# A change to a kernel

A Trainium2 kernel in raw Bass. Each change is traced through the code before it is run; then its result is given, and at the end why.

## The inputs

The reference program's inputs, by name, type and shape:

~~~text
x: float32 [32, 64, 128]
ctx_768: float32 [32, 64, 96]
L0_attn_key_param_tokens: float32 [512, 128]
L0_attn_value_param_tokens: float32 [512, 128]
L0_xattn_Wq: float32 [128, 1024]
L0_xattn_Wk: float32 [96, 1024]
L0_xattn_Wv: float32 [96, 1024]
L0_xattn_Wo: float32 [1024, 128]
L0_xattn_bo: float32 [128]
L0_ffn_W1: float32 [8, 128, 512]
L0_ffn_b1: float32 [8, 512]
L0_ffn_W2: float32 [8, 512, 128]
L0_ffn_b2: float32 [8, 128]
L0_ffn_Wr: float32 [128, 8]
L0_ffn_br: float32 [8]
~~~

## The kernel

This version passes the check below. Parts that the changes do not touch are left out, as marked.

~~~python
import math
from contextlib import ExitStack
import concourse.bass as bass
from concourse import mybir
ALU = mybir.AluOpType
ACT = mybir.ActivationFunctionType
F32 = mybir.dt.float32
F32R = mybir.dt.float32r
BF16 = mybir.dt.bfloat16
I32 = mybir.dt.int32
U32 = mybir.dt.uint32
AX = mybir.AxisListType
P = 128
EPS = 1e-5
def build_program(nc, x, ctx, key, value, wq, wk, wv, wo, bo, w1, b1, w2, b2, wr, br, out):
    B, L, D = x.shape
    C = ctx.shape[2]
    S = key.shape[0]
    INNER = wq.shape[1]
    DH = 64
    H = INNER // DH
    HP = H // 2
    E, _, F = w1.shape
    T = B * L
    NT = T // P
    SC = S // P
    FC = F // P
    NB = T // 512
    CB = T // 256
    assert D == P and L == DH and H * DH == INNER and T % 512 == 0
    U = 6
    TILES = -(-(NT + E - 1) // U) * U
    ROUNDS = TILES // U
    REGION = T + P
    SPARE = TILES - NT
    PADS = 3
    ROW = D + 4
    GATE, TOKEN = D, D + 1
    EW = F + FC + D
    SCALE = 1.0 / 8.0
# ... lines 41 to 43 left out
    routed = nc.dram_tensor("routed_rows", [E * REGION + SPARE * P, ROW], F32).ap()
    es = ExitStack()
    with es:
        def sb(name, shape, dt=F32):
            return es.enter_context(nc.sbuf_tensor(name, shape, dt))
        def pb(name, shape):
            return es.enter_context(nc.psum_tensor(name, shape, F32))
        def sem(name):
            return es.enter_context(nc.semaphore(name))
        ident = sb("ident", [P, P])
        ones = sb("ones", [P, 1])
        ones_b = sb("ones_b", [P, P], BF16)
        before_b = sb("before_b", [P, P], BF16)
        minus_half = sb("minus_half", [P, 4])
        eps = sb("eps", [P, 4])
        table_in = sb("table_in", [P, 1])
        expert_no = sb("expert_no", [P, E])
        region_base = sb("region_base", [P, E])
# ... lines 62 to 67 left out
        br_all = sb("br_all", [P, E])
        wr_sb = sb("wr_sb", [P, E])
# ... lines 70 to 79 left out
        x1b_all = sb("x1b_all", [P, NT, D])
# ... lines 81 to 108 left out
        ctxt = sb("ctxt", [C, 2, 256])
# ... lines 110 to 118 left out
        pt_sb = sb("pt_sb", [P, HP, P])
        r2 = sb("r2", [P, D])
# ... lines 121 to 125 left out
        x2t = sb("x2t", [P, P])
        lg = sb("lg", [P, E])
# ... lines 128 to 133 left out
        oh_b = sb("oh_b", [P, E], BF16)
        seen_b = sb("seen_b", [P, E], BF16)
        place = sb("place", [P, E])
# ... lines 137 to 152 left out
        pad_at = sb("pad_at", [1, E], I32)
        taken = [0]
        def part(*shape):
            size = math.prod(shape)
            at, taken[0] = taken[0], taken[0] + size
            assert taken[0] <= 2 * H * 256
            flat = kf[:, at:at + size]
            if len(shape) == 1:
                return flat
            if len(shape) == 2:
                return flat.rearrange("p (a n) -> p a n", n=shape[1])
            return flat.rearrange("p (a c n) -> p a c n", c=shape[1], n=shape[2])
        xs = part(U, ROW)
        token = part(U, 1)
        ew = part(U, EW)
        xst = part(2, P)
        ht = part(2, FC, P)
        yb = part(2, D)
        r3 = part(2, D)
        st3 = part(2, 6)
        mv3 = part(2, 2)
        rs3 = part(2, 1)
        ve3 = part(1)
        ot = part(U, D)
        b01 = pb("b01", [P, 1024])
        b23 = pb("b23", [P, 1024])
# ... lines 179 to 181 left out
        b7 = pb("b7", [P, 512])
        bank = [b01[:, 0:512], b01[:, 512:1024], b23[:, 0:512], b23[:, 512:1024],
                b4[:, :], b5[:, :], b6[:, :], b7[:, :]]
        sc_bank = (bank[2], bank[3], bank[0])
        s_ps = b01[:, :].rearrange("p (h k) -> p h k", k=L)
        pt_ps = b23[:, :].rearrange("p (c q) -> p c q", q=P)
        key_in_ok, value_in_ok, ctx_in_ok = sem("key_in_ok"), sem("value_in_ok"), [sem("ctx_in_ok0"), sem("ctx_in_ok1")]
# ... lines 189 to 202 left out
        kz_ps, kz_ok = sem("kz_ps"), sem("kz_ok")
# ... lines 204 to 207 left out
        r2_ok, st2_ok, mv2_ok, ve2_ok, rs2_ok, x2_ok = (sem("r2_ok"), sem("st2_ok"), sem("mv2_ok"), sem("ve2_ok"),
                                                          sem("rs2_ok"), sem("x2_ok"))
        x2t_ps, x2t_ok, lg_ps, lg_ok, lmax_ok, lidx_ok, lidf_ok, oh_ok, ld_ok, lsum_ok = (
            sem("x2t_ps"), sem("x2t_ok"), sem("lg_ps"), sem("lg_ok"), sem("lmax_ok"), sem("lidx_ok"),
            sem("lidf_ok"), sem("oh_ok"), sem("ld_ok"), sem("lsum_ok"))
        rank_ps, place_ok, seen_up, placed_ok, placed2, row_ok, pos_ok = (
            sem("rank_ps"), sem("place_ok"), sem("seen_up"), sem("placed_ok"), sem("placed2"), sem("row_ok"), sem("pos_ok"))
        scat_ok = [sem("scat_ok0"), sem("scat_ok1")]
        count_ps, tab, table_ok = sem("count_ps"), sem("tab"), sem("table_ok")
# ... lines 217 to 220 left out
        yb_ok, r3_ok, st3_ok, mv3_ok, ve3_ok, rs3_ok, o3_ok = (sem("yb_ok"), sem("r3_ok"), sem("st3_ok"),
                                                                 sem("mv3_ok"), sem("ve3_ok"), sem("rs3_ok"), sem("o3_ok"))
        token_ok = sem("token_ok")
        out_ok = [sem(f"out_ok{n}") for n in range(U)]
        CONSTS = 12
        def wait(eng, s, n):
            if not isinstance(n, int) or n > 0:
                eng.wait_ge(s, n)
        def waits_apart(eng, *waits):
            counts = [n if isinstance(n, int) else eng.to_reg(n) for _, n in waits]
            eng.wait_ge(const_ok, 1)
            for (s, _), n in zip(waits, counts):
                wait(eng, s, n)
        def tiles(eng, slot):
            for u in range(U):
                slot(0, u)
            with eng.Fori(1, ROUNDS - 1) as i:
                for u in range(U):
                    slot(i, u)
            for u in range(U):
                slot(ROUNDS - 1, u)
        def ahead(i, u, n):
            if isinstance(i, int) and U * i + u + n >= TILES:
                return None
            return i + (u + n) // U, (u + n) % U
        block = es.enter_context(nc.Block())
        @block.sync
        def _(sp):
            sp.dma_start(key_in[:, :, :], key.rearrange("(c p) d -> p c d", p=P)).then_inc(key_in_ok, 16)
            for n in range(NB):
                sp.dma_start(x_in[:, n, :, :], xf[512 * n:512 * (n + 1), :].rearrange("(c p) d -> p c d", p=P)
                             ).then_inc(x_in_ok[n], 16)
                if n == 0:
                    sp.dma_start(value_in[:, :, :], value.rearrange("(c p) d -> p c d", p=P)).then_inc(value_in_ok, 16)
            sp.dma_start(bo_all[:, :], bo.partition_broadcast(P)).then_inc(small_in_ok, 16)
            sp.dma_start(br_all[:, :], br.partition_broadcast(P)).then_inc(small_in_ok, 16)
            sp.dma_start(wr_sb[:, :], wr).then_inc(small_in_ok, 16)
            sp.dma_start(b1_in[:, :], b1.rearrange("e (c p) -> (e c) p", p=P)).then_inc(small_in_ok, 16)
            sp.dma_start(wq_in, wq).then_inc(wqk_in_ok, 16)
            sp.dma_start(wk_in, wk).then_inc(wqk_in_ok, 16)
            sp.dma_start(wv_in, wv).then_inc(wvo_in_ok, 16)
            sp.dma_start(wo_in, wo.rearrange("(c p) n -> p c n", p=P)).then_inc(wvo_in_ok, 16)
            for n in range(2):
                sp.dma_start(ctx_in[:, n, :, :], cf[256 * n:256 * (n + 1), :].rearrange("(c p) d -> p c d", p=P)
                             ).then_inc(ctx_in_ok[n], 16)
            sp.dma_start(ew_all[:, :, 0:F], w1.rearrange("e d f -> d e f")).then_inc(experts_in_ok, 16)
            sp.dma_start(ew_all[:, :, F + FC:EW], b2.partition_broadcast(P)).then_inc(experts_in_ok, 16)
            sp.dma_start(w2_all[:, :, :, :], w2.rearrange("e (c p) d -> p e c d", p=P)).then_inc(experts_in_ok, 16)
            sp.wait_ge(const_ok, CONSTS)
            for n in range(SPARE):
                sp.dma_start(routed[E * REGION + P * n:E * REGION + P * (n + 1), :], pad_row[:, 0, :]
                             ).then_inc(spare_ok, 16)
            def ctx_load(n, slot):
                sp.wait_ge(ctxt_ps, n - 1)
                sp.dma_start(ctx_in[:, slot, :, :],
                             cf[bass.ds(n * 256, 256), :].rearrange("(c p) d -> p c d", p=P)
                             ).then_inc(ctx_in_ok[slot], 16)
            with sp.Fori(0, (CB - 2) // 2) as i:
                ctx_load(2 * i + 2, 0)
                ctx_load(2 * i + 3, 1)
            sp.wait_ge(pad_at_ok, 1)
            for e in range(E):
                at = sp.value_load(pad_at[0:1, e:e + 1], min_val=e * REGION, max_val=e * REGION + T + P - PADS * P)
                sp.dma_start(routed[bass.ds(at, PADS * P), :].rearrange("(c p) r -> p c r", p=P), pad_row[:, :, :]
                             ).then_inc(pad_ok, 16)
            sp.wait_ge(table_ok, 1)
            sp.wait_ge(spare_ok, 16 * SPARE)
            for n in range(2):
                sp.wait_ge(scat_ok[n], 16 * (NT // 2))
            def tile_load(i, u):
                wait(sp, token_ok, U * i + u - U + 1)
                at = sp.value_load(row_of[0:1, bass.ds(U * i + u, 1)], min_val=0,
                                   max_val=E * REGION + (SPARE - 1) * P)
                sp.dma_start(xs[:, u, :], routed[bass.ds(at, P), :]).then_inc(xs_ok[u], 16)
            tiles(sp, tile_load)
            for u in range(U):
                sp.wait_ge(out_ok[u], 16 * ROUNDS)
        @block.gpsimd
        def _(pl):
            g = nc.gpsimd
            g.memset(ident[:, :], 0.0).then_inc(const_ok, 1)
            pl.wait_ge(const_ok, 1)
            g.affine_select(out=ident[:, :], in_=ident[:, :], compare_op=ALU.not_equal, fill=1.0, base=0,
                            pattern=[[-1, P]], channel_multiplier=1).then_inc(const_ok, 1)
            g.memset(ones[:, :], 1.0).then_inc(const_ok, 1)
            g.memset(minus_half[:, :], -0.5).then_inc(const_ok, 1)
            g.memset(ones_b[:, :], 1.0).then_inc(const_ok, 1)
            g.memset(pad_row[:, :, :], 0.0).then_inc(const_ok, 1)
            pl.wait_ge(const_ok, 6)
            g.affine_select(out=before_b[:, :], in_=ones_b[:, :], compare_op=ALU.is_gt, fill=0.0, base=0,
                            pattern=[[1, P]], channel_multiplier=-1).then_inc(const_ok, 1)
            g.iota(pad_row[:, :, TOKEN].bitcast(I32), [[0, PADS]], base=2 * T, channel_multiplier=0
                   ).then_inc(const_ok, 1)
            g.iota(token_no[:, :], [[P, NT]], base=0, channel_multiplier=1).then_inc(const_ok, 1)
            g.iota(expert_no[:, :], [[1, E]], base=0, channel_multiplier=0,
                   allow_small_or_imprecise_dtypes=True).then_inc(const_ok, 1)
# ... lines 317 to 331 left out
            def norm_inverses(n):
                pl.wait_ge(ssv_ok, n + 1)
                wait(pl, r1_ok, n)
                g.tensor_tensor(inv[:, :], ssv[:, :], minus_half[:, :], ALU.pow).then_inc(inv_ok, 1)
            def scales1(n):
                pl.wait_ge(mv1_ok, n + 1)
                g.tensor_tensor(ve1[:, :], mv1[:, :, 1], eps[:, :], ALU.add).then_inc(ve1_ok, 1)
                pl.wait_ge(ve1_ok, n + 1)
                wait(pl, x1_ok, n)
                g.tensor_tensor(rs1[:, :], ve1[:, :], minus_half[:, :], ALU.pow).then_inc(rs1_ok, 1)
            def add_bias(n):
                pl.wait_ge(x1_ok, n + 1)
                g.tensor_tensor(x1b_all[:, 4 * n:4 * n + 4, :], x1[:, n % 2, :, :],
                                bo_all[:, :].unsqueeze(1).broadcast_to([P, 4, D]), ALU.add).then_inc(x1b_ok, 1)
# ... lines 346 to 351 left out
            def x1t_copy(p, s):
                wait(pl, s_ready, p - 1)
                src = x1t_all[:, P * p:P * (p + 1)] if isinstance(p, int) else x1t_all[:, bass.ds(p * P, P)]
                g.tensor_copy(x1t[:, s % 2, :], src).then_inc(x1t_ok, 1)
            def rstd(p):
                pl.wait_ge(mv2_ok, p + 1)
                g.tensor_tensor(ve2[:, :], mv2[:, 1:2], eps[:, 0:1], ALU.add).then_inc(ve2_ok, 1)
                pl.wait_ge(ve2_ok, p + 1)
                g.tensor_tensor(rs2[:, :], ve2[:, :], minus_half[:, 0:1], ALU.pow).then_inc(rs2_ok, 1)
# ... lines 361 to 368 left out
            def slot(p, s, last=False):
                if not (isinstance(p, int) and p == 0):
                    scatter(p - 1, s - 1)
                rstd(p)
                if not (last and s >= 2):
                    x1t_copy(p + 2, s)
# ... lines 375 to 384 left out
            scatter(NT - 1, 1)
            def scatter_out(i, u):
                waits_apart(pl, (o3_ok, U * i + u + 1))
                g.indirect_dma_start(out=of,
                                     out_offset=bass.IndirectOffsetOnAxis(ap=token[:, u, :].bitcast(U32), axis=0),
                                     in_=ot[:, u, :], in_offset=None, bounds_check=last_token,
                                     oob_is_err=False).then_inc(out_ok[u], 16)
            def slot(i, u):
                if not (isinstance(i, int) and U * i + u == 0):
                    scatter_out(*((i, u - 1) if u else (i - 1, U - 1)))
                pl.wait_ge(mv3_ok, U * i + u + 1)
                wait(pl, o3_ok, U * i + u - 1)
                g.tensor_tensor(ve3[:, :], mv3[:, u % 2, 1:2], eps[:, 0:1], ALU.add).then_inc(ve3_ok, 1)
                pl.wait_ge(ve3_ok, U * i + u + 1)
                g.tensor_tensor(rs3[:, u % 2, :], ve3[:, :], minus_half[:, 0:1], ALU.pow).then_inc(rs3_ok, 1)
            tiles(pl, slot)
            scatter_out(ROUNDS - 1, U - 1)
        @block.tensor
        def _(pe):
            mm = nc.tensor.matmul
# ... lines 405 to 409 left out
            def x_transposes(n):
                pe.wait_ge(x_in_ok[n], 16)
                wait(pe, x_lo_ok, n)
                for c in range(4):
                    t = nc.tensor.transpose(bank[1][:, P * c:P * (c + 1)], x_in[:, n, c, :], ident[:, :])
                t.then_inc(xt_ps, 1)
# ... lines 416 to 431 left out
            def square_sums(n):
                pe.wait_ge(sqsum_ok, 3 * (n + 1))
                wait(pe, ssv_ok, n)
                for t in range(4):
                    m = mm(bank[6][:, t:t + 1], ss_sb[:, n % 2, P * t:P * (t + 1)], ones[:, :], start=True, stop=True)
                m.then_inc(ss_ps, 1)
# ... lines 438 to 447 left out
            def x1_transposes(n):
                pe.wait_ge(x1_ok, n + 1)
                wait(pe, x1t_all_ok, n)
                for c in range(4):
                    t = nc.tensor.transpose(bank[7][:, P * c:P * (c + 1)], x1[:, n % 2, c, :], ident[:, :])
                t.then_inc(x1t_ps, 1)
# ... lines 454 to 495 left out
            def ctx_transposes(n, slot, p=None):
                pe.wait_ge(ctx_in_ok[slot], 8 * (n - slot) + 16)
                wait(pe, ctxt_ok, n)
                if p is None:
                    pe.wait_ge(x1t_all_ok, NB - 1)
                else:
                    wait(pe, place_ok, p)
                for c in range(2):
                    t = nc.tensor.transpose(bank[7][0:C, P * c:P * (c + 1)], ctx_in[:, slot, c, :], ident[:, :])
                t.then_inc(ctxt_ps, 1)
            def keys(n, q, i):
                if i == 0:
                    pe.wait_ge(ctxt_lo_ok, n + 1)
                wait(pe, kz_ok, 16 * n + i - 1)
                for c in range(2):
                    h = 2 * i + c
                    o = bank[4 + i % 2][:, 256 * c:256 * (c + 1)]
                    ah, al = a_hi[:, h % 2, h // 2, :], a_lo[:, h % 2, h // 2, :]
                    mm(o, ah, ctxt_hi[:, q, :], start=True, stop=False)
                    mm(o, ah, ctxt_lo[:, q, :], start=False, stop=False)
                    m = mm(o, al, ctxt_hi[:, q, :], start=False, stop=True)
                m.then_inc(kz_ps, 1)
            def values(n, q, i):
                pair, b, half = i // 4, i // 2 % 2, i % 2
                wait(pe, kz_ok, 16 * n + 8 + i - 1)
                at = P * pair + L * b
                for h2 in range(2):
                    m = mm(bank[4 + i % 2][DH * h2:DH * (h2 + 1), :], ctxt[:, q, at:at + L],
                           b_sb[:, h2, 4 * half:4 * half + 4, :].rearrange("c a d -> c (a d)"), start=True, stop=True)
                m.then_inc(kz_ps, 1)
            def cross_scores(p, s):
                q, j = s // 2 % 2, s % 2
                pe.wait_ge(x1t_ok, p + 1)
                wait(pe, sub_ok, p)
                pe.wait_ge(kz_ok, 8 * (p - j) + 8)
                for half in range(2):
                    for b in range(2):
                        at = P * j + L * b
                        m = mm(bank[half][L * b:L * (b + 1), :].rearrange("q (h k) -> q h k", k=L),
                               x1t[:, s % 2, L * b:L * (b + 1)], kp_all[:, q, 8 * half:8 * half + 8, at:at + L],
                               start=True, stop=True)
                m.then_inc(s_ready, 1)
            def prob_transposes(p):
                pe.wait_ge(pn_ok, p + 1)
                wait(pe, pt_ok, p)
                for c in range(HP):
                    t = nc.tensor.transpose(pt_ps[:, c, :], pn_sb[:, 2 * c:2 * c + 2, :].rearrange("p a k -> p (a k)"),
                                            ident[:, :])
                t.then_inc(pt_ready, 1)
            def attend(p, s):
                q, j = s // 2 % 2, s % 2
                pe.wait_ge(pt_ok, p + 1)
                wait(pe, r2_ok, p)
                pe.wait_ge(kz_ok, 8 * (p - j) + 16)
                for c in range(HP):
                    for b in range(2):
                        m = mm(bank[6][L * b:L * (b + 1), 0:D], pt_sb[:, c, L * b:L * (b + 1)],
                               z_all[:, q, j, b, c, :], start=(c == 0), stop=(c == HP - 1))
                m.then_inc(o2_ps, 1)
            def x2_transpose(p, j, has_ctx):
                pe.wait_ge(x2_ok, p + 1)
                wait(pe, place_ok, p)
                if isinstance(p, int) and p == NT - 2:
                    pe.wait_ge(pad_at_ok, 1)
                if has_ctx is not None:
                    pe.wait_ge(ctxt_ok, has_ctx + 1)
                nc.tensor.transpose(bank[7][:, 0:P], row[:, j, 0:D], ident[:, :]).then_inc(x2t_ps, 1)
            def router_logits(p):
                pe.wait_ge(x2t_ok, p + 1)
                mm(bank[7][:, 256:256 + E], x2t[:, :], wr_sb[:, :], start=True, stop=True).then_inc(lg_ps, 1)
            def ranks(p):
                pe.wait_ge(oh_ok, p + 1)
                wait(pe, seen_up, p)
                o = bank[7][:, 384:384 + E]
                mm(o, before_b[:, :], oh_b[:, :], start=True, stop=False)
                mm(o, ones_b[:, :], seen_b[:, :], start=False, stop=True).then_inc(rank_ps, 1)
            def expert_counts(pairs):
                pe.wait_ge(seen_up, pairs)
                wait(pe, place_ok, pairs)
                mm(bank[7][:, 384:384 + E], ones_b[:, :], seen_b[:, :], start=True, stop=True).then_inc(count_ps, 1)
            def slot(p, s, last=False):
                j = s % 2
                more = not (last and s >= 2)
                n, q = blk(p) + 1, (s // 2 + 1) % 2
                def kz(*groups):
                    if more:
                        for i in groups:
                            (keys, values)[j](n, q, i)
                prob_transposes(p)
                if not (last and s == 3):
                    cross_scores(p + 1, s + 1)
                if not (isinstance(p, int) and p == 0):
                    ranks(p - 1)
                kz(0, 1)
                attend(p, s)
                if last and s == 2:
                    expert_counts(NT - 2)
                kz(2)
                has_ctx = j == 1 and not (last and s >= 1)
                if has_ctx:
                    ctx_transposes(n + 1, (s // 2) % 2, p)
                kz(3, 4, 5)
                x2_transpose(p, j, n + 1 if has_ctx else None)
                kz(6)
                router_logits(p)
                kz(7)
            def blk(p):
                return p // 2 if isinstance(p, int) else blk_of[0]
# ... lines 604 to 621 left out
            for i in range(8):
                keys(0, 0, i)
            pe.wait_ge(b1t_ok, 1)
            cross_scores(0, 0)
            for i in range(8):
                values(0, 0, i)
            for s in range(4):
                slot(s, s)
# ... lines 630 to 637 left out
            def transpose_rows(i, u):
                pe.wait_ge(xs_ok[u], 16 * (i + 1))
                nc.tensor.transpose(bank[u % 2][:, 0:P], xs[:, u, 0:D], ident[:, :]).then_inc(xst_ps, 1)
            def hidden(i, u):
                t = U * i + u
                pe.wait_ge(ew_ok, t + 1)
                pe.wait_ge(xst_ok, t + 1)
                for c in range(FC):
                    m = mm(bank[2 + u % 2][:, P * c:P * (c + 1)], ew[:, u, P * c:P * (c + 1)], xst[:, u % 2, :],
                           start=True, stop=True)
                m.then_inc(h_ps, 1)
# ... lines 649 to 656 left out
            def slot(i, u):
                e = pe.value_load(expert_of[0:1, bass.ds(U * i + u, 1)], min_val=0, max_val=E - 1)
                if ahead(i, u, 2):
                    transpose_rows(*ahead(i, u, 2))
                if ahead(i, u, 1):
                    hidden(*ahead(i, u, 1))
                project(i, u, e)
# ... lines 664 to 670 left out
        def _(act):
            a = nc.scalar.activation
            def split_x(n):
                act.wait_ge(xt_ps, n + 1)
                wait(act, sc_ps, SC * n)
                a(x_hi[:, :], bank[1], ACT.Copy).then_inc(x_hi_ok, 1)
            def gelu(n, c):
                i = SC * n + c
                act.wait_ge(sc_ps, i + 1)
                if c == 0:
                    wait(act, o1_ps, n - 1)
                a(g_sb[:, n % 2, c, :], sc_bank[i % 3], ACT.Gelu).then_inc(gelu_ok, 1)
            def square(n, c):
                act.wait_ge(gelu_ok, SC * n + c + 1)
                wait(act, sqsum_ok, 3 * n)
                a(sq_sb[:, c, :], g_sb[:, n % 2, c, :], ACT.Square).then_inc(sq_ok, 1)
            def x1t_copy(n):
                act.wait_ge(x1t_ps, n + 1)
                a(x1t_all[:, 512 * n:512 * (n + 1)], bank[7], ACT.Copy).then_inc(x1t_all_ok, 1)
# ... lines 690 to 710 left out
            def ab_copy(i):
                act.wait_ge(ab_ps, i + 1)
                half, h2 = i // 2 % 2, i % 2
                src = bank[2 + i % 4][0:C, :].rearrange("c (a d) -> c a d", d=D)
                if i < 4:
                    a(a_hi[:, h2, 4 * half:4 * half + 4, :], src, ACT.Copy).then_inc(a_hi_ok, 1)
                else:
                    a(b_sb[:, h2, 4 * half:4 * half + 4, :], src, ACT.Copy).then_inc(b_ok, 1)
            def ctx_copy(n, slot):
                act.wait_ge(ctxt_ps, n + 1)
                a(ctxt[:, slot, :], bank[7][0:C, 0:256], ACT.Copy).then_inc(ctxt_ok, 1)
            for i in range(4):
                ab_copy(i)
            ctx_copy(0, 0)
            ab_copy(4)
            ab_copy(5)
            ctx_copy(1, 1)
# ... lines 728 to 732 left out
            x1t_copy(NB - 1)
            def kz_copy(n, q, k):
                act.wait_ge(kz_ps, 16 * n + k + 1)
                src = bank[4 + k % 2]
                if k < 8:
                    dst = kp_all[:, q, 2 * k:2 * k + 2, :]
                    src = src.rearrange("p (c t) -> p c t", t=256)
                else:
                    i = k - 8
                    pair, b, half = i // 4, i // 2 % 2, i % 2
                    dst = z_all[:, q, pair, b, 4 * half:4 * half + 4, :]
                    src = src.rearrange("p (c t) -> p c t", t=D)
                a(dst, src, ACT.Copy).then_inc(kz_ok, 1)
            def exps(p):
                act.wait_ge(sub_ok, p + 1)
                wait(act, pn_ok, p)
                a(pe_sb[:, :, :], ps_sb[:, :, :], ACT.Exp, scale=SCALE).then_inc(exp_ok, 1)
            def gate_exp(p):
                act.wait_ge(ld_ok, p + 1)
                wait(act, row_ok, p)
                a(lexp[:, :], ld[:, :], ACT.Exp, accum_out=lsum[:, :]).then_inc(lsum_ok, 1)
            def prob_copy(p):
                act.wait_ge(pt_ready, p + 1)
                a(pt_sb[:, :, :], pt_ps, ACT.Copy).then_inc(pt_ok, 1)
            def x2t_copy(p):
                act.wait_ge(x2t_ps, p + 1)
                a(x2t[:, :], bank[7][:, 0:P], ACT.Copy).then_inc(x2t_ok, 1)
            def slot(p, s, n, last=False):
                j, q = s % 2, (s // 2 + 1) % 2
                def kz(*groups):
                    if not (last and s >= 2):
                        for k in groups:
                            kz_copy(n, q, 8 * j + k)
                prob_copy(p)
                kz(0)
                if not (isinstance(p, int) and p == 0):
                    gate_exp(p - 1)
                kz(1)
                if not (last and s == 3):
                    exps(p + 1)
                kz(2)
                if j == 1 and not (last and s >= 1):
                    ctx_copy(n + 1, (s // 2) % 2)
                kz(3, 4, 5)
                x2t_copy(p)
                kz(6, 7)
            a(table_in[:, :], eps[:, 0:1], ACT.Exp)
            for k in range(16):
                if k == 12:
                    exps(0)
# ... lines 783 to 791 left out
            def transposed_copy(i, u):
                t = U * i + u
                act.wait_ge(xst_ps, t + 1)
                wait(act, h_ps, t - 1)
                a(xst[:, u % 2, :], bank[u % 2][:, 0:P], ACT.Copy).then_inc(xst_ok, 1)
            def gelus(i, u):
                t = U * i + u
                act.wait_ge(h_ps, t + 1)
                wait(act, y_ps, t - 1)
                for c in range(FC):
                    a(ht[:, u % 2, c, :], bank[2 + u % 2][:, P * c:P * (c + 1)], ACT.Gelu,
                      bias=ew[:, u, F + c:F + c + 1]).then_inc(h_ok, 1)
            def slot(i, u):
                if ahead(i, u, 2):
                    transposed_copy(*ahead(i, u, 2))
                if ahead(i, u, 1):
                    gelus(*ahead(i, u, 1))
# ... lines 809 to 814 left out
        def _(dve):
# ... lines 816 to 820 left out
            def split_x(n):
                dve.wait_ge(x_hi_ok, n + 1)
                wait(dve, sc_ps, SC * n)
                v.tensor_tensor(x_lo[:, :], bank[1], x_hi[:, :].bitcast(F32), ALU.subtract).then_inc(x_lo_ok, 1)
            def mean_squares(n):
                dve.wait_ge(ss_ps, n + 1)
                wait(dve, inv_ok, n)
                v.tensor_scalar(ssv[:, :], bank[6][:, 0:4], 1.0 / S, None, ALU.mult).then_inc(ssv_ok, 1)
# ... lines 829 to 886 left out
            def split_ctx(n, slot):
                dve.wait_ge(ctxt_ok, n + 1)
                wait(dve, kz_ps, 16 * (n - 1) - 8)
                v.tensor_copy(ctxt_hi[:, slot, :], ctxt[:, slot, :]).then_inc(ctxt_hi_ok, 1)
                dve.wait_ge(ctxt_hi_ok, n + 1)
                v.tensor_tensor(ctxt_lo[:, slot, :], ctxt[:, slot, :], ctxt_hi[:, slot, :].bitcast(F32), ALU.subtract
                                ).then_inc(ctxt_lo_ok, 1)
            def heads(t):
                return t[:, :].unsqueeze(2).broadcast_to([P, H, L])
            def maxes(p):
                dve.wait_ge(s_ready, p + 1)
                v.reduce_max(smax[:, :], s_ps, AX.X).then_inc(max_ok, 1)
            def subtract_max(p):
                dve.wait_ge(max_ok, p + 1)
                wait(dve, exp_ok, p)
                v.tensor_tensor(ps_sb[:, :, :], s_ps, heads(smax), ALU.subtract).then_inc(sub_ok, 1)
            def sums(p):
                dve.wait_ge(exp_ok, p + 1)
                v.reduce_sum(psum_l[:, :], pe_sb[:, :, :], AX.X).then_inc(sum_ok, 1)
            def normalise(p):
                dve.wait_ge(sum_ok, p + 1)
                v.reciprocal(pinv[:, :], psum_l[:, :]).then_inc(pinv_ok, 1)
                dve.wait_ge(pinv_ok, p + 1)
                wait(dve, pt_ready, p)
                v.tensor_tensor(pn_sb[:, :, :], pe_sb[:, :, :], heads(pinv), ALU.mult).then_inc(pn_ok, 1)
            def at(tensor, p):
                return tensor[:, p, :] if isinstance(p, int) else tensor[:, bass.ds(p, 1), :]
            def stats2(p):
                dve.wait_ge(o2_ps, p + 1)
                v.tensor_tensor(r2[:, :], bank[6][:, 0:D], at(x1b_all, p), ALU.add).then_inc(r2_ok, 1)
                dve.wait_ge(r2_ok, p + 1)
                v.bn_stats(st2[:, :], r2[:, :]).then_inc(st2_ok, 1)
                waits_apart(dve, (x2_ok, p), (st2_ok, p + 1))
                v.bn_aggr(mv2[:, :], st2[:, :]).then_inc(mv2_ok, 1)
            def norm2(p, s):
                dve.wait_ge(rs2_ok, p + 1)
                if not (isinstance(p, int) and p < 2):
                    dve.wait_ge(scat_ok[s % 2], 8 * (p - s % 2))
                v.tensor_scalar(row[:, s % 2, 0:D], r2[:, :], mv2[:, 0:1], rs2[:, :], ALU.subtract, ALU.mult
                                ).then_inc(x2_ok, 1)
            def choose(p):
                dve.wait_ge(lg_ps, p + 1)
                v.tensor_tensor(lg[:, :], bank[7][:, 256:256 + E], br_all[:, :], ALU.add).then_inc(lg_ok, 1)
                waits_apart(dve, (lg_ok, p + 1))
                v.max(lmax[:, :], lg[:, :]).then_inc(lmax_ok, 1)
                waits_apart(dve, (lmax_ok, p + 1))
                v.max_index(lidx[:, :], lmax[:, :], lg[:, :]).then_inc(lidx_ok, 1)
                v.tensor_scalar(ld[:, :], lg[:, :], lmax[:, 0:1], None, ALU.subtract).then_inc(ld_ok, 1)
                dve.wait_ge(lidx_ok, p + 1)
                v.tensor_copy(lidf[:, :], lidx[:, 0:1]).then_inc(lidf_ok, 1)
                dve.wait_ge(lidf_ok, p + 1)
                wait(dve, rank_ps, p)
                v.tensor_scalar(oh_b[:, :], expert_no[:, :], lidf[:, :], None, ALU.is_equal).then_inc(oh_ok, 1)
            def finish_row(p, s):
                dve.wait_ge(rank_ps, p + 1)
                v.tensor_tensor(place[:, :], bank[7][:, 384:384 + E], region_base[:, :], ALU.add
                                ).then_inc(place_ok, 1)
                v.tensor_tensor(seen_b[:, :], seen_b[:, :], oh_b[:, :], ALU.add).then_inc(seen_up, 1)
                dve.wait_ge(place_ok, p + 1)
                v.tensor_tensor(placed[:, :], place[:, :], oh_b[:, :], ALU.mult).then_inc(placed_ok, 1)
                dve.wait_ge(lsum_ok, p + 1)
                v.reciprocal(row[:, s % 2, GATE:GATE + 1], lsum[:, :])
                src = token_no[:, p:p + 1] if isinstance(p, int) else token_no[:, bass.ds(p, 1)]
                v.tensor_copy(row[:, s % 2, TOKEN:TOKEN + 1].bitcast(I32), src).then_inc(row_ok, 1)
                dve.wait_ge(placed_ok, p + 1)
                v.reduce_sum(posf[:, :], placed[:, :], AX.X).then_inc(placed2, 1)
                dve.wait_ge(placed2, p + 1)
                v.tensor_copy(posi[:, s % 2:s % 2 + 1], posf[:, :]).then_inc(pos_ok, 1)
            def slot(p, s, n, last=False):
                more = not (last and s == 3)
                if more:
                    maxes(p + 1)
                    subtract_max(p + 1)
                if not (isinstance(p, int) and p == 0):
                    finish_row(p - 1, (s - 1) % 2)
                stats2(p)
                if last and s == 2:
                    dve.wait_ge(count_ps, 1)
                    v.tensor_tensor(pad_at[:, :], bank[7][0:1, 384:384 + E], region_base[0:1, :], ALU.add
                                    ).then_inc(pad_at_ok, 1)
                if more:
                    sums(p + 1)
                norm2(p, s)
                if more:
                    normalise(p + 1)
                if s % 2 == 1 and not (last and s >= 1):
                    split_ctx(n + 1, (s // 2) % 2)
                choose(p)
# ... lines 975 to 984 left out
                    slot(4 * i + s, s, 2 * i + s // 2 + 1)
            for s in range(4):
                slot(NT - 4 + s, s, (NT - 4 + s) // 2 + 1, last=True)
            finish_row(NT - 1, 1)
            steps = [0]
            def step(ins):
                steps[0] += 1
                ins.then_inc(tab, 1)
                dve.wait_ge(tab, steps[0])
            dve.wait_ge(count_ps, 2)
            dve.wait_ge(seen_ok, 6)
            counts = bank[7][0:1, 384:384 + E]
            step(v.tensor_scalar(n_int[:, :], counts, float(P - 1), None, ALU.add))
            step(v.tensor_scalar(n_sh[:, :], n_int[:, :], 7, None, ALU.logical_shift_right))
            step(v.tensor_copy(tiles_e[:, :], n_sh[:, :]))
# ... lines 1000 to 1010 left out
            step(v.reduce_sum(skip_n[:, :], skip[:, :, :], AX.X))
            v.tensor_tensor(row_of[:, :], skip_n[:, :], tile_row[:, :], ALU.add).then_inc(table_ok, 1)
            dve.wait_ge(table_ok, 1)
            dve.wait_ge(experts_in_ok, 48)
            dve.wait_ge(b1t_ok, 1)
            def expert_load(i, u):
                return dve.value_load(expert_of[0:1, bass.ds(U * i + u, 1)], min_val=0, max_val=E - 1)
            def expert_copy(i, u, e):
                wait(dve, h_ok, FC * (U * i + u - U + 1))
                v.tensor_copy(ew[:, u, :], ew_all[:, bass.ds(e, 1), :]).then_inc(ew_ok, 1)
            def norm3(i, u):
                t = U * i + u
                dve.wait_ge(rs3_ok, t + 1)
                v.tensor_scalar(ot[:, u, :], r3[:, u % 2, :], mv3[:, u % 2, 0:1], rs3[:, u % 2, :],
                                ALU.subtract, ALU.mult).then_inc(o3_ok, 1)
            def scales3(i, u):
                waits_apart(dve, (st3_ok, U * i + u + 1))
                v.bn_aggr(mv3[:, u % 2, :], st3[:, u % 2, :]).then_inc(mv3_ok, 1)
            def slot(i, u):
                t, b = U * i + u, u % 2
                before = None if isinstance(i, int) and t == 0 else ((i, u - 1) if u else (i - 1, U - 1))
                after = ahead(i, u, 4)
                if after:
                    e = expert_load(*after)
                dve.wait_ge(y_ps, t + 1)
                v.tensor_tensor(yb[:, b, :], bank[4 + b][:, 0:D], ew[:, u, F + FC:EW], ALU.add).then_inc(yb_ok, 1)
                if before:
                    scales3(*before)
                if after:
                    expert_copy(*after, e)
                dve.wait_ge(yb_ok, t + 1)
                v.scalar_tensor_tensor(r3[:, b, :], yb[:, b, :], xs[:, u, GATE:GATE + 1], xs[:, u, 0:D],
                                       ALU.mult, ALU.add).then_inc(r3_ok, 1)
                if not (isinstance(i, int) and i == 0):
                    dve.wait_ge(out_ok[u], 16 * i)
                v.tensor_copy(token[:, u, :], xs[:, u, TOKEN:TOKEN + 1]).then_inc(token_ok, 1)
                if before:
                    norm3(*before)
                dve.wait_ge(r3_ok, t + 1)
                v.bn_stats(st3[:, b, :], r3[:, b, :]).then_inc(st3_ok, 1)
            for u in range(4):
                expert_copy(0, u, expert_load(0, u))
            tiles(dve, slot)
            scales3(ROUNDS - 1, U - 1)
            norm3(ROUNDS - 1, U - 1)
_INS = ["x", "ctx_768", "L0_attn_key_param_tokens", "L0_attn_value_param_tokens", "L0_xattn_Wq", "L0_xattn_Wk",
        "L0_xattn_Wv", "L0_xattn_Wo", "L0_xattn_bo", "L0_ffn_W1", "L0_ffn_b1", "L0_ffn_W2", "L0_ffn_b2",
        "L0_ffn_Wr", "L0_ffn_br"]
def kernel(**inputs):
# ... lines 1060 to 1065 left out
    for name in _INS:
        a = np.ascontiguousarray(inputs[name])
        arrays[f"in_{name}"] = a
        args.append(nc.dram_tensor(f"in_{name}", a.shape, mb.dt.from_np(a.dtype), kind="ExternalInput").ap())
    args.append(nc.dram_tensor("out", (32, 64, 128), mb.dt.float32, kind="ExternalOutput").ap())
# ... lines 1071 to 1074 left out
~~~

## The check

Each version is built for the chip and then run in the instruction-level simulator with its race detector on. The run must end, and the outputs must be finite and agree with the reference within bounds. A version can fail by a data race, a semaphore race, a deadlock, NaN or inf, wrong values, a read of memory that it has not written, or a refusal by the build. The simulator fills memory that was never written with NaN and refuses most reads of bytes that still belong to an earlier tile. The race detector takes semaphore waits and drains, with what follows from them, as order. Queue order serves between TensorE's matmuls and transposes, except in the row-tile case below; on another engine it does not order a compute instruction's write after an earlier compute instruction's read, whatever the distance. It also counts as data races, when nothing orders them, two engines on one PSUM bank and 32-partition quadrant, reads included; two matmuls from different row tiles of one tiling mode into one bank and quadrant; and two Pool instructions in which different Q7 cores both read or both write the same 16 partitions, the cores being counted from each operand's start partition. A wait on an engine's compute instruction covers its earlier compute instructions. Most reads of SBUF or PSUM bytes last written under another tensor's name are refused, padding included.

## Change 1, to the kernel above

~~~diff
--- before.py
+++ after.py
@@ -29,8 +29,9 @@
     CB = T // 256
     assert D == P and L == DH and H * DH == INNER and T % 512 == 0
     U = 6
-    TILES = -(-(NT + E - 1) // U) * U
-    ROUNDS = TILES // U
+    TILES = NT + E - 1
+    ROUNDS = -(-TILES // U)
+    LAST = TILES - U * (ROUNDS - 1)
     REGION = T + P
     SPARE = TILES - NT
     PADS = 3
@@ -168,10 +169,10 @@
         xst = part(2, P)
         ht = part(2, FC, P)
         yb = part(2, D)
-        r3 = part(2, D)
-        st3 = part(2, 6)
-        mv3 = part(2, 2)
-        rs3 = part(2, 1)
+        r3 = part(3, D)
+        st3 = part(3, 6)
+        mv3 = part(3, 2)
+        rs3 = part(3, 1)
         ve3 = part(1)
         ot = part(U, D)
         b01 = pb("b01", [P, 1024])
@@ -182,6 +183,8 @@
         b7 = pb("b7", [P, 512])
         bank = [b01[:, 0:512], b01[:, 512:1024], b23[:, 0:512], b23[:, 512:1024],
                 b4[:, :], b5[:, :], b6[:, :], b7[:, :]]
+        o2_bank, lg_bank, rank_bank = bank[7][:, 256:384], bank[7][:, 384:392], bank[7][:, 400:408]
+        kz_bank = (bank[4], bank[5], bank[6])
         sc_bank = (bank[2], bank[3], bank[0])
         s_ps = b01[:, :].rearrange("p (h k) -> p h k", k=L)
         pt_ps = b23[:, :].rearrange("p (c q) -> p c q", q=P)
@@ -237,12 +240,14 @@
             with eng.Fori(1, ROUNDS - 1) as i:
                 for u in range(U):
                     slot(i, u)
-            for u in range(U):
+            for u in range(LAST):
                 slot(ROUNDS - 1, u)
         def ahead(i, u, n):
             if isinstance(i, int) and U * i + u + n >= TILES:
                 return None
             return i + (u + n) // U, (u + n) % U
+        def back(i, u, n):
+            return (i, u - n) if u >= n else (i - 1, u - n + U)
         block = es.enter_context(nc.Block())
         @block.sync
         def _(sp):
@@ -294,7 +299,7 @@
                 sp.dma_start(xs[:, u, :], routed[bass.ds(at, P), :]).then_inc(xs_ok[u], 16)
             tiles(sp, tile_load)
             for u in range(U):
-                sp.wait_ge(out_ok[u], 16 * ROUNDS)
+                sp.wait_ge(out_ok[u], 16 * (ROUNDS if u < LAST else ROUNDS - 1))
         @block.gpsimd
         def _(pl):
             g = nc.gpsimd
@@ -390,15 +395,15 @@
                                      in_=ot[:, u, :], in_offset=None, bounds_check=last_token,
                                      oob_is_err=False).then_inc(out_ok[u], 16)
             def slot(i, u):
-                if not (isinstance(i, int) and U * i + u == 0):
-                    scatter_out(*((i, u - 1) if u else (i - 1, U - 1)))
+                if not (isinstance(i, int) and U * i + u < 2):
+                    scatter_out(*back(i, u, 2))
                 pl.wait_ge(mv3_ok, U * i + u + 1)
-                wait(pl, o3_ok, U * i + u - 1)
-                g.tensor_tensor(ve3[:, :], mv3[:, u % 2, 1:2], eps[:, 0:1], ALU.add).then_inc(ve3_ok, 1)
+                g.tensor_tensor(ve3[:, :], mv3[:, u % 3, 1:2], eps[:, 0:1], ALU.add).then_inc(ve3_ok, 1)
                 pl.wait_ge(ve3_ok, U * i + u + 1)
-                g.tensor_tensor(rs3[:, u % 2, :], ve3[:, :], minus_half[:, 0:1], ALU.pow).then_inc(rs3_ok, 1)
+                g.tensor_tensor(rs3[:, u % 3, :], ve3[:, :], minus_half[:, 0:1], ALU.pow).then_inc(rs3_ok, 1)
             tiles(pl, slot)
-            scatter_out(ROUNDS - 1, U - 1)
+            scatter_out(ROUNDS - 1, LAST - 2)
+            scatter_out(ROUNDS - 1, LAST - 1)
         @block.tensor
         def _(pe):
             mm = nc.tensor.matmul
@@ -503,13 +508,15 @@
                 for c in range(2):
                     t = nc.tensor.transpose(bank[7][0:C, P * c:P * (c + 1)], ctx_in[:, slot, c, :], ident[:, :])
                 t.then_inc(ctxt_ps, 1)
+            def kz_free(k, i):
+                wait(pe, kz_ok, k + (i - 2 if i >= 3 else (-1, 0, -2)[i]))
             def keys(n, q, i):
                 if i == 0:
                     pe.wait_ge(ctxt_lo_ok, n + 1)
-                wait(pe, kz_ok, 16 * n + i - 1)
+                kz_free(16 * n, i)
                 for c in range(2):
                     h = 2 * i + c
-                    o = bank[4 + i % 2][:, 256 * c:256 * (c + 1)]
+                    o = kz_bank[i % 3][:, 256 * c:256 * (c + 1)]
                     ah, al = a_hi[:, h % 2, h // 2, :], a_lo[:, h % 2, h // 2, :]
                     mm(o, ah, ctxt_hi[:, q, :], start=True, stop=False)
                     mm(o, ah, ctxt_lo[:, q, :], start=False, stop=False)
@@ -517,10 +524,10 @@
                 m.then_inc(kz_ps, 1)
             def values(n, q, i):
                 pair, b, half = i // 4, i // 2 % 2, i % 2
-                wait(pe, kz_ok, 16 * n + 8 + i - 1)
+                kz_free(16 * n + 8, i)
                 at = P * pair + L * b
                 for h2 in range(2):
-                    m = mm(bank[4 + i % 2][DH * h2:DH * (h2 + 1), :], ctxt[:, q, at:at + L],
+                    m = mm(kz_bank[i % 3][DH * h2:DH * (h2 + 1), :], ctxt[:, q, at:at + L],
                            b_sb[:, h2, 4 * half:4 * half + 4, :].rearrange("c a d -> c (a d)"), start=True, stop=True)
                 m.then_inc(kz_ps, 1)
             def cross_scores(p, s):
@@ -549,7 +556,7 @@
                 pe.wait_ge(kz_ok, 8 * (p - j) + 16)
                 for c in range(HP):
                     for b in range(2):
-                        m = mm(bank[6][L * b:L * (b + 1), 0:D], pt_sb[:, c, L * b:L * (b + 1)],
+                        m = mm(o2_bank[L * b:L * (b + 1), :], pt_sb[:, c, L * b:L * (b + 1)],
                                z_all[:, q, j, b, c, :], start=(c == 0), stop=(c == HP - 1))
                 m.then_inc(o2_ps, 1)
             def x2_transpose(p, j, has_ctx):
@@ -562,17 +569,17 @@
                 nc.tensor.transpose(bank[7][:, 0:P], row[:, j, 0:D], ident[:, :]).then_inc(x2t_ps, 1)
             def router_logits(p):
                 pe.wait_ge(x2t_ok, p + 1)
-                mm(bank[7][:, 256:256 + E], x2t[:, :], wr_sb[:, :], start=True, stop=True).then_inc(lg_ps, 1)
+                mm(lg_bank, x2t[:, :], wr_sb[:, :], start=True, stop=True).then_inc(lg_ps, 1)
             def ranks(p):
                 pe.wait_ge(oh_ok, p + 1)
                 wait(pe, seen_up, p)
-                o = bank[7][:, 384:384 + E]
+                o = rank_bank
                 mm(o, before_b[:, :], oh_b[:, :], start=True, stop=False)
                 mm(o, ones_b[:, :], seen_b[:, :], start=False, stop=True).then_inc(rank_ps, 1)
             def expert_counts(pairs):
                 pe.wait_ge(seen_up, pairs)
                 wait(pe, place_ok, pairs)
-                mm(bank[7][:, 384:384 + E], ones_b[:, :], seen_b[:, :], start=True, stop=True).then_inc(count_ps, 1)
+                mm(rank_bank, ones_b[:, :], seen_b[:, :], start=True, stop=True).then_inc(count_ps, 1)
             def slot(p, s, last=False):
                 j = s % 2
                 more = not (last and s >= 2)
@@ -582,10 +589,10 @@
                         for i in groups:
                             (keys, values)[j](n, q, i)
                 prob_transposes(p)
+                if not (isinstance(p, int) and p == 0):
+                    ranks(p - 1)
                 if not (last and s == 3):
                     cross_scores(p + 1, s + 1)
-                if not (isinstance(p, int) and p == 0):
-                    ranks(p - 1)
                 kz(0, 1)
                 attend(p, s)
                 if last and s == 2:
@@ -622,8 +629,9 @@
             for i in range(8):
                 keys(0, 0, i)
             pe.wait_ge(b1t_ok, 1)
+            values(0, 0, 0)
             cross_scores(0, 0)
-            for i in range(8):
+            for i in range(1, 8):
                 values(0, 0, i)
             for s in range(4):
                 slot(s, s)
@@ -721,6 +729,7 @@
                 a(ctxt[:, slot, :], bank[7][0:C, 0:256], ACT.Copy).then_inc(ctxt_ok, 1)
             for i in range(4):
                 ab_copy(i)
+            a(table_in[:, :], eps[:, 0:1], ACT.Exp)
             ctx_copy(0, 0)
             ab_copy(4)
             ab_copy(5)
@@ -733,7 +742,7 @@
             x1t_copy(NB - 1)
             def kz_copy(n, q, k):
                 act.wait_ge(kz_ps, 16 * n + k + 1)
-                src = bank[4 + k % 2]
+                src = kz_bank[k % 8 % 3]
                 if k < 8:
                     dst = kp_all[:, q, 2 * k:2 * k + 2, :]
                     src = src.rearrange("p (c t) -> p c t", t=256)
@@ -776,7 +785,6 @@
                 kz(3, 4, 5)
                 x2t_copy(p)
                 kz(6, 7)
-            a(table_in[:, :], eps[:, 0:1], ACT.Exp)
             for k in range(16):
                 if k == 12:
                     exps(0)
@@ -913,7 +921,7 @@
                 return tensor[:, p, :] if isinstance(p, int) else tensor[:, bass.ds(p, 1), :]
             def stats2(p):
                 dve.wait_ge(o2_ps, p + 1)
-                v.tensor_tensor(r2[:, :], bank[6][:, 0:D], at(x1b_all, p), ALU.add).then_inc(r2_ok, 1)
+                v.tensor_tensor(r2[:, :], o2_bank, at(x1b_all, p), ALU.add).then_inc(r2_ok, 1)
                 dve.wait_ge(r2_ok, p + 1)
                 v.bn_stats(st2[:, :], r2[:, :]).then_inc(st2_ok, 1)
                 waits_apart(dve, (x2_ok, p), (st2_ok, p + 1))
@@ -926,7 +934,7 @@
                                 ).then_inc(x2_ok, 1)
             def choose(p):
                 dve.wait_ge(lg_ps, p + 1)
-                v.tensor_tensor(lg[:, :], bank[7][:, 256:256 + E], br_all[:, :], ALU.add).then_inc(lg_ok, 1)
+                v.tensor_tensor(lg[:, :], lg_bank, br_all[:, :], ALU.add).then_inc(lg_ok, 1)
                 waits_apart(dve, (lg_ok, p + 1))
                 v.max(lmax[:, :], lg[:, :]).then_inc(lmax_ok, 1)
                 waits_apart(dve, (lmax_ok, p + 1))
@@ -937,11 +945,11 @@
                 dve.wait_ge(lidf_ok, p + 1)
                 wait(dve, rank_ps, p)
                 v.tensor_scalar(oh_b[:, :], expert_no[:, :], lidf[:, :], None, ALU.is_equal).then_inc(oh_ok, 1)
+            def read_ranks(p):
+                dve.wait_ge(rank_ps, p + 1)
+                v.tensor_tensor(place[:, :], rank_bank, region_base[:, :], ALU.add).then_inc(place_ok, 1)
+                v.tensor_tensor(seen_b[:, :], seen_b[:, :], oh_b[:, :], ALU.add).then_inc(seen_up, 1)
             def finish_row(p, s):
-                dve.wait_ge(rank_ps, p + 1)
-                v.tensor_tensor(place[:, :], bank[7][:, 384:384 + E], region_base[:, :], ALU.add
-                                ).then_inc(place_ok, 1)
-                v.tensor_tensor(seen_b[:, :], seen_b[:, :], oh_b[:, :], ALU.add).then_inc(seen_up, 1)
                 dve.wait_ge(place_ok, p + 1)
                 v.tensor_tensor(placed[:, :], place[:, :], oh_b[:, :], ALU.mult).then_inc(placed_ok, 1)
                 dve.wait_ge(lsum_ok, p + 1)
@@ -954,6 +962,8 @@
                 v.tensor_copy(posi[:, s % 2:s % 2 + 1], posf[:, :]).then_inc(pos_ok, 1)
             def slot(p, s, n, last=False):
                 more = not (last and s == 3)
+                if not (isinstance(p, int) and p == 0):
+                    read_ranks(p - 1)
                 if more:
                     maxes(p + 1)
                     subtract_max(p + 1)
@@ -962,7 +972,7 @@
                 stats2(p)
                 if last and s == 2:
                     dve.wait_ge(count_ps, 1)
-                    v.tensor_tensor(pad_at[:, :], bank[7][0:1, 384:384 + E], region_base[0:1, :], ALU.add
+                    v.tensor_tensor(pad_at[:, :], rank_bank[0:1, :], region_base[0:1, :], ALU.add
                                     ).then_inc(pad_at_ok, 1)
                 if more:
                     sums(p + 1)
@@ -985,6 +995,7 @@
                     slot(4 * i + s, s, 2 * i + s // 2 + 1)
             for s in range(4):
                 slot(NT - 4 + s, s, (NT - 4 + s) // 2 + 1, last=True)
+            read_ranks(NT - 1)
             finish_row(NT - 1, 1)
             steps = [0]
             def step(ins):
@@ -993,7 +1004,7 @@
                 dve.wait_ge(tab, steps[0])
             dve.wait_ge(count_ps, 2)
             dve.wait_ge(seen_ok, 6)
-            counts = bank[7][0:1, 384:384 + E]
+            counts = rank_bank[0:1, :]
             step(v.tensor_scalar(n_int[:, :], counts, float(P - 1), None, ALU.add))
             step(v.tensor_scalar(n_sh[:, :], n_int[:, :], 7, None, ALU.logical_shift_right))
             step(v.tensor_copy(tiles_e[:, :], n_sh[:, :]))
@@ -1018,41 +1029,40 @@
             def expert_copy(i, u, e):
                 wait(dve, h_ok, FC * (U * i + u - U + 1))
                 v.tensor_copy(ew[:, u, :], ew_all[:, bass.ds(e, 1), :]).then_inc(ew_ok, 1)
-            def norm3(i, u):
-                t = U * i + u
-                dve.wait_ge(rs3_ok, t + 1)
-                v.tensor_scalar(ot[:, u, :], r3[:, u % 2, :], mv3[:, u % 2, 0:1], rs3[:, u % 2, :],
-                                ALU.subtract, ALU.mult).then_inc(o3_ok, 1)
             def scales3(i, u):
                 waits_apart(dve, (st3_ok, U * i + u + 1))
-                v.bn_aggr(mv3[:, u % 2, :], st3[:, u % 2, :]).then_inc(mv3_ok, 1)
+                v.bn_aggr(mv3[:, u % 3, :], st3[:, u % 3, :]).then_inc(mv3_ok, 1)
+            def norm3(i, u):
+                dve.wait_ge(rs3_ok, U * i + u + 1)
+                v.tensor_scalar(ot[:, u, :], r3[:, u % 3, :], mv3[:, u % 3, 0:1], rs3[:, u % 3, :],
+                                ALU.subtract, ALU.mult).then_inc(o3_ok, 1)
             def slot(i, u):
                 t, b = U * i + u, u % 2
-                before = None if isinstance(i, int) and t == 0 else ((i, u - 1) if u else (i - 1, U - 1))
                 after = ahead(i, u, 4)
                 if after:
                     e = expert_load(*after)
                 dve.wait_ge(y_ps, t + 1)
                 v.tensor_tensor(yb[:, b, :], bank[4 + b][:, 0:D], ew[:, u, F + FC:EW], ALU.add).then_inc(yb_ok, 1)
-                if before:
-                    scales3(*before)
+                if not (isinstance(i, int) and t < 1):
+                    scales3(*back(i, u, 1))
                 if after:
                     expert_copy(*after, e)
                 dve.wait_ge(yb_ok, t + 1)
-                v.scalar_tensor_tensor(r3[:, b, :], yb[:, b, :], xs[:, u, GATE:GATE + 1], xs[:, u, 0:D],
+                v.scalar_tensor_tensor(r3[:, u % 3, :], yb[:, b, :], xs[:, u, GATE:GATE + 1], xs[:, u, 0:D],
                                        ALU.mult, ALU.add).then_inc(r3_ok, 1)
                 if not (isinstance(i, int) and i == 0):
                     dve.wait_ge(out_ok[u], 16 * i)
                 v.tensor_copy(token[:, u, :], xs[:, u, TOKEN:TOKEN + 1]).then_inc(token_ok, 1)
-                if before:
-                    norm3(*before)
+                if not (isinstance(i, int) and t < 2):
+                    norm3(*back(i, u, 2))
                 dve.wait_ge(r3_ok, t + 1)
-                v.bn_stats(st3[:, b, :], r3[:, b, :]).then_inc(st3_ok, 1)
+                v.bn_stats(st3[:, u % 3, :], r3[:, u % 3, :]).then_inc(st3_ok, 1)
             for u in range(4):
                 expert_copy(0, u, expert_load(0, u))
             tiles(dve, slot)
-            scales3(ROUNDS - 1, U - 1)
-            norm3(ROUNDS - 1, U - 1)
+            scales3(ROUNDS - 1, LAST - 1)
+            norm3(ROUNDS - 1, LAST - 2)
+            norm3(ROUNDS - 1, LAST - 1)
 _INS = ["x", "ctx_768", "L0_attn_key_param_tokens", "L0_attn_value_param_tokens", "L0_xattn_Wq", "L0_xattn_Wk",
         "L0_xattn_Wv", "L0_xattn_Wo", "L0_xattn_bo", "L0_ffn_W1", "L0_ffn_b1", "L0_ffn_W2", "L0_ffn_b2",
         "L0_ffn_Wr", "L0_ffn_br"]
~~~

### Trace

**Step 1. The diff, in order.**
- Constants: with T = 2048 and NT = 16 (E = 8, since `rank_bank` is 8 wide), TILES goes 24 → 23, ROUNDS stays 4, LAST = 5, SPARE goes 8 → 7.
- `r3`, `st3`, `mv3`, `rs3`: ring of 2 → 3.
- PSUM names: `o2_bank` = bank 7 columns 256:384, `lg_bank` = 384:392, `rank_bank` = 400:408; `kz_bank` = banks 4, 5, 6.
- `tiles`: last round runs LAST slots; `back` is new; the final `out_ok` counts change.
- Pool expert phase: scatter lags by 2; `wait(pl, o3_ok, U * i + u - 1)` is gone; indices are `u % 3`.
- PE: `kz_free`; keys and values over three banks; `attend` writes bank 7 instead of 6; logits and ranks change columns; `ranks(p - 1)` moves before `cross_scores`; `values(0, 0, 0)` moves before `cross_scores(0, 0)`.
- ACT: Exp warm-up moves; `kz_copy` source changes.
- DVE: `stats2`, `choose` and the counts read new columns; `read_ranks` is split off and moved to the head of the slot; norm3 lags by 2.

**Step 2. Tiles and space.** 23 tiles make three rounds of 6 and one of 5. `ahead` stops at TILES, so no slot touches t = 23. `out_ok[5]` receives 3 scatters and the end waits for 16·3; the others receive 4. The tail scatters are t = 21 and 22, after slot 22 scattered 20. None is missed. The ring growth adds 128 + 6 + 2 + 1 = 137 elements per partition to `kf`. With F = 512, the total is 792 + 6 + 3864 + 256 + 1024 + 256 + 384 + 18 + 6 + 3 + 1 + 768 = 7378. The limit 2·H·256 is 8192 at H = 16. F is inferred from one bank per hidden tile; the fit looks sound.

**Step 3. Does `kz_free` guard each bank?** Eight groups use banks 4,5,6,4,5,6,4,5, then restart at 4.
- i = 0 reuses bank 4 from index k−2 and needs kz_ok ≥ k−1: `-1`.
- i = 1 reuses bank 5 from k−1 and needs k: `0`.
- i = 2 reuses bank 6 from k−3 and needs k−2: `-2`.
- i ≥ 3 needs k+i−2, which is given.

`src = kz_bank[k % 8 % 3]` matches on ACT. The main-loop handover holds.

**Step 4. First use of bank 6.** `keys(0, 0, 2)` now has no kz wait. Bank 6 was last read by `mean_squares(3)` on DVE. In the old code this group needed kz_ok ≥ 1, and that copy follows `x1t_copy(NB - 1)` on ACT, so `x1_transposes(3)` must precede the keys on PE. That transpose has `pe.wait_ge(x1_ok, n + 1)` with 4. The x1 chain passes through the mean squares (stats1 and norm1 bodies are left out). The old order therefore carries over.

**Step 5. Start-up cycle?** ACT runs `exps(0)` before copy 12 and needs `cross_scores(0)`. PE issues that after index 8, waiting kz_ok ≥ 8, and copies 0 to 7 precede `exps(0)`. No cycle appears.

**Step 6. Accumulation in bank 7.** `start=True` clears bits over the whole bank in the written quadrants, as the Trainium skill's PSUM page states. Attend is one uninterrupted run of c = 0..7 on PE, and ranks is two consecutive matmuls. No other start falls inside either group, and the columns are disjoint. The values are not harmed this way.

**Step 7. Is `attend(p)` ordered after the DVE read of the ranks?** Bank 7 now holds both. Take p = 1.
- PE: `prob_transposes(1)`, `ranks(0)` (rank_ps = 1), `cross_scores(2)`, kz(0, 1), `attend(1)`.
- DVE slot 1 begins with `read_ranks(0)`: `dve.wait_ge(rank_ps, p + 1)`, then a read of `rank_bank` on all partitions, giving place_ok = 1.

PE would need place_ok ≥ 1, or anything later on DVE, before attend(1). Its waits are:
- `ranks(0)`: oh_ok ≥ 1, from `choose(0)` in DVE slot 0, before the read.
- `cross_scores(2)`: sub_ok ≥ 2, from `subtract_max(1)` in DVE slot 0; x1t_ok ≥ 3, from Pool `x1t_copy(2)`, which needs s_ready ≥ 1 and at most `rstd(0)`; kz_ok ≥ 24.
- kz(0, 1) at base 24: kz_ok ≥ 23 and ≥ 24, the copies of ACT slot 0.
- `attend(1)`: pt_ok ≥ 2, the first ACT instruction of slot 1, from pn_ok 2 of DVE slot 0; r2_ok ≥ 1, `stats2(0)`; kz_ok ≥ 16.

Every source precedes `read_ranks(0)`. PE writes bank 7 columns 256:384 while DVE may read columns 400:408 in the same quadrants. Disjoint columns do not help: the PSUM page puts the collision at bank × quadrant. In the old code attend wrote bank 6, and the next bank 7 writer carried `wait(pe, place_ok, p)`. That wait did not go along with attend.

**Step 8. A middle trip.** At p = 8, attend waits pt_ok ≥ 9, r2_ok ≥ 8, kz_ok ≥ 80; `read_ranks(7)` gives place_ok = 8. Nothing on the path covers it. At p = 15 the kz groups are absent, so there are fewer waits still.

**Step 9. The o2 read against the next bank 7 writers.** In odd slots PE follows attend(p) with kz(2) and `ctx_transposes(n + 1, …, p)`, whose waits include place_ok ≥ p. `stats2(p)` reads `o2_bank` later in the DVE slot, with r2_ok = p + 1. Slot 1 asks only place_ok ≥ 1, so the transpose into columns 0:256 is unordered with that read. ACT's `ctx_copy` read also conflicts with it. At p = 14, `expert_counts(14)` asks seen_up and place_ok ≥ 14, which do not cover `stats2(14)` either. `x2_transpose` waits x2_ok ≥ p + 1, which does cover stats2.

**Step 10. Expert rings.** r3(t) overwrites r3(t−3), read by norm3(t−3) in DVE slot t−1. `scales3(t−1)` waits st3_ok ≥ t, whose bn_stats follows that norm3, so the overwrite is ordered. The rs3 write on Pool is covered by mv3_ok ≥ t + 1.

`ve3` is a single buffer. Pool writes ve3(t) after pow(t−1) reads it, and rs3_ok ≥ t is needed. `scatter_out(t−2)` gives o3_ok ≥ t−1, hence only rs3_ok ≥ t−1. mv3_ok ≥ t + 1 follows norm3(t−2), again rs3_ok ≥ t−1. The old scatter_out(t−1) waited o3_ok ≥ t. This is a second-phase write after an unordered read.

**Step 11. Weighing.** No cycle or refused operand shows in the printed lines, and the values would be right if timing were kind. Three unordered pairs were found. The earliest is around slot 1: attend(1) writing bank 7 against `read_ranks(0)`, followed by the context transpose against `stats2(1)`, and much later `ve3`. The forecast is a race report on a PSUM bank shared by PE and DVE.

Verdict before the run: it fails with a data race (chance of passing: 3 in 100).

### Result

The version failed with a data race.

~~~text
PsumBankConflict: PSUM bank conflict (core 0): PE WRITE(b7) and the earlier DVE READ(b7) both use PSUM bank 7, partitions 0-31, and nothing orders them: the earlier instruction is DVE instruction #115 and engine PE is only synchronized with DVE instructions through #114.
Prior Instruction I-4189 : DVE TensorTensor wait:S[rank_ps]>=1 out=[dt.float32@place_set:[[8, 128], [1, 8]]] in=[dt.float32@b7_set+400:[[512, 128], [1, 8]], dt.float32@region_base_set:[[8, 128], [1, 8]]] op=AluOpType.add  update:S[place_ok]++1
Current Instruction I-1430 :  PE Matmult wait:S[kz_ok]>=16 out=[dt.float32@b7_set+256:[[512, 64], [1, 128]]] in=[dt.float32@z_all_set+2048:[[8192, 128], [1, 128]], dt.float32@pt_sb_set:[[1024, 128], [1, 64]]] start_tensor_calc=True stop_tensor_calc=False tile_size=(128, 64) tile_position=(0, 0) 
~~~

## Trying a fix

Step 7 found it: `Matmult` I-1430, `kz_ok`>=16, at `b7_set+256` is `attend(1)`; I-4189, DVE #115 at `b7_set+400`, is `read_ranks(0)`. PE knows only #114. `attend` needs `place_ok`; steps 9 and 10 name further gaps, needing `r2_ok` and `rs3_ok`.

~~~diff
--- before.py
+++ after.py
@@ -399,4 +399,5 @@
                     scatter_out(*back(i, u, 2))
                 pl.wait_ge(mv3_ok, U * i + u + 1)
+                wait(pl, rs3_ok, U * i + u)
                 g.tensor_tensor(ve3[:, :], mv3[:, u % 3, 1:2], eps[:, 0:1], ALU.add).then_inc(ve3_ok, 1)
                 pl.wait_ge(ve3_ok, U * i + u + 1)
@@ -505,5 +506,5 @@
                     pe.wait_ge(x1t_all_ok, NB - 1)
                 else:
-                    wait(pe, place_ok, p)
+                    wait(pe, r2_ok, p + 1)
                 for c in range(2):
                     t = nc.tensor.transpose(bank[7][0:C, P * c:P * (c + 1)], ctx_in[:, slot, c, :], ident[:, :])
@@ -554,4 +555,5 @@
                 pe.wait_ge(pt_ok, p + 1)
                 wait(pe, r2_ok, p)
+                wait(pe, place_ok, p)
                 pe.wait_ge(kz_ok, 8 * (p - j) + 16)
                 for c in range(HP):
@@ -597,4 +599,5 @@
                 attend(p, s)
                 if last and s == 2:
+                    pe.wait_ge(r2_ok, p + 1)
                     expert_counts(NT - 2)
                 kz(2)
~~~

`place_ok` orders `attend(p)` after `read_ranks(p - 1)`; `r2_ok` at p + 1 orders the context transpose and `expert_counts(14)` after `stats2`; `rs3_ok` frees `ve3`. No cycle appears: `ranks(p - 1)` precedes `attend(p)` on PE, and everything `stats2(p)` needs is issued before the new waits. `r2_ok` stays out of `expert_counts`, whose final call would want a seventeenth count. The left-out table lines, now at 23 tiles, are the main remaining risk. Chance of passing: 80 in 100.

The patched version passed the check.

The run confirms `place_ok` for the reported pair, without proving any other hunk alone; the patched version was not run on a chip. The three bank 7 waits and `rs3_ok` cure the gaps found. Given up are attend's overlap with the rank read, the overlap of the context transpose and of `expert_counts(14)` with the read in `stats2`, and, with `ve3` still single, any overlap of its add with the previous pow. "final call" of `expert_counts` was inferred from left-out lines, though `count_ps` reaching 2 supports it.

## Why change 1 failed

The deciding rule is in the check's text and on the Trainium skill's PSUM page: two engines on one bank and quadrant collide, disjoint columns and reads included. Before the change attend wrote bank 6, so only later bank 7 writers needed the wait for the rank read. That page measured PSUM_COLLISION and mostly wrong data in the colliding reads on trn2, so on a chip an overlap of the two accesses would raise that error and could spoil the rank read (this kernel: not run).

The trace in hindsight. The forecast was right. Step 7 decided it, and its wait counts recount correctly. Its list of PE waits leaves out the two in `prob_transposes(1)`: pn_ok >= 2, from `normalise(1)` in DVE slot 0, and pt_ok >= 1, from `prob_copy(0)` in ACT slot 0. Neither changes anything.

Step 11 is false: "Three unordered pairs were found". Steps 7, 9 and 10 name five: attend with read_ranks, the context transpose with stats2, `ctx_copy` with stats2, `expert_counts` with stats2, and `ve3`.

The failing run stopped at the first, so no run showed the other four, which rest on the code. The patched version closes all five: `place_ok` the first, `r2_ok` the three with stats2, `rs3_ok` the scratch.

Step 9 says "In odd slots" too broadly: at p = 13 and 15 `has_ctx` is false and no context transpose follows, which leaves its finding for slot 1 as it is.

Step 2 inferred F; the pass supports the space fit. Step 4 leaned on the left-out stats1 and norm1, and no conflict on bank 6 shows in the pass.

To carry over. When a matmul output moves into a PSUM bank that another engine also accesses, list every access to that bank and quadrant, columns ignored. Check that waits, or what follows from them, order the moved write after the other engines' earlier accesses, and order the next access by another engine, read or write, after the read of the moved result. Between TensorE's matmuls and transposes queue order serves, except between different row tiles of one tiling mode in one bank and quadrant.
